# A change to a kernel

A Trainium2 kernel in raw Bass. Each change is traced through the code before it is run; then its result is given, and at the end why.

## The inputs

From the reference program:

~~~python
kernel_name = 'mk_xattn_seq_d1_seqx_r4_59fe81'
~~~

The reference program's inputs, by name, type and shape:

~~~text
x: float32 [2, 1024, 256]
ctx_1024: float32 [2, 77, 256]
L0_xattn_Wq_s: float32 [16, 256, 16]
L0_xattn_bq_s: float32 [16, 16]
L0_xattn_Wk_s: float32 [16, 256, 16]
L0_xattn_bk_s: float32 [16, 16]
L0_xattn_Wv_s: float32 [16, 256, 16]
L0_xattn_bv_s: float32 [16, 16]
L0_xattn_W1: float32 [256, 256]
L0_xattn_b1: float32 [256]
L0_xattn_g1: float32 [256]
L0_xattn_be1: float32 [256]
L0_xattn_Wq_c: float32 [16, 256, 16]
L0_xattn_bq_c: float32 [16, 16]
L0_xattn_Wk_c: float32 [16, 256, 16]
L0_xattn_bk_c: float32 [16, 16]
L0_xattn_Wv_c: float32 [16, 256, 16]
L0_xattn_bv_c: float32 [16, 16]
L0_xattn_W2: float32 [256, 256]
L0_xattn_b2: float32 [256]
L0_xattn_g2: float32 [256]
L0_xattn_be2: float32 [256]
L0_xattn_g3: float32 [256]
L0_xattn_be3: float32 [256]
L0_xattn_Wf1: float32 [256, 1024]
L0_xattn_bf1: float32 [1024]
L0_xattn_Wf2: float32 [1024, 256]
L0_xattn_bf2: float32 [256]
~~~

## The kernel

This version passes the check below. Parts that the changes do not touch are left out, as marked.

~~~python
from contextlib import ExitStack
import concourse.bass as bass
from concourse import mybir
ALU = mybir.AluOpType
ACT = mybir.ActivationFunctionType
AX = mybir.AxisListType
F32 = mybir.dt.float32
F32R = mybir.dt.float32r
BF16 = mybir.dt.bfloat16
P = 128
B, T, C, H, D = 2, 1024, 256, 16, 16
S_CTX = 77
FF = 4 * C
EPS = 1e-5
HI, LO = 0, 1
PASSES = [(HI, HI), (HI, LO), (LO, HI)]
KC = C // P
CHUNK = 512
CT = CHUNK // P
NCH = B * T // CHUNK
TILES = T // P
GH = 4
NG = B * H // GH
GW = GH * D
PARTS = 3
# ... lines 26 to 31 left out
BANK = 512
M_BANKS = 3
S_BANKS = 3
P_SLOTS = 3
BQ_S, BK_S, BQ_C, BK_C, G1, BE1, G2, BE2, G3, BE3, BF1 = 0, 2, 4, 6, 8, 10, 12, 14, 16, 18, 20
NCOLS = 20 + FF // P
# ... lines 38 to 44 stand in the diff
        self.steps = []
        for tiles in ([[0], [1], [2], [3], [4, 5], [6, 7]] if causal else [[0]]):
            off, pieces = 0, []
            for i in tiles:
                w = T - i * P if causal else T
                pieces.append((i, T - w, w, off))
                off += w
            self.steps.append((pieces, off))
        self.n_steps = len(self.steps)
        self.units = [(ui, h, k) for ui, (_, width) in enumerate(self.steps)
                      for h in range(GH) for k in range(-(-width // BANK))]
        self.chunks = []
        for t in range(TILES):
            keys_t = (t + 1) * P if causal else keys
            for s in range(0, keys_t, BANK):
# ... lines 60 to 67 stand in the diff
                out.append(at / total)
                at += c
            return out
        unit_at = spread([self.unit_width(u) + BANK for u in range(len(self.units))])
# ... lines 72 to 80 stand in the diff
            for u, (ui, h, k) in enumerate(self.units):
                while stream and stream[0][0] <= g + unit_at[u] + lead:
                    use(stream.pop(0)[1])
                self.pe.append(("score", g, u))
                if u + 1 == len(self.units) or self.units[u + 1][0] != ui:
                    if ui:
# ... lines 87 to 92 stand in the diff
        ui, _, k = self.units[u]
# ... lines 94 to 111 stand in the diff
    def masks(self, g, ui):
# ... lines 113 to 120 stand in the diff
    if not isinstance(value, int) or value > 0:
        eng.wait_ge(sem, value)
def build(nc, x, w_qkv, w_ctx, w_mid, w_f1, w_f2, ctx_t, cols, rows, out):
# ... lines 124 to 131 left out
    with ExitStack() as ctx:
        def sb(name, shape, dt=F32):
            return ctx.enter_context(nc.sbuf_tensor(name, shape, dt))
        def sem(name):
            return ctx.enter_context(nc.semaphore(name))
        xs = sb("xs", [P, NCH * CT, C])
        wmid = sb("wmid", [P, KC, 3 * C])
# ... lines 139 to 145 left out
        heads_out = arena_h[:, :].rearrange("p (g t) -> p g t", g=NG // 2)
        recips = sb("recips", [P, T])
        sums = sb("sums", [P, 2 * GH * T // P])
        n_qkv, n_ctx = KC * 3 * C, KC * 2 * C
# ... lines 150 to 161 stand in the diff
        max_b = sb("max_b", [P, 2, GH, 4])
        neg_m = sb("neg_m", [P, GH * TILES])
        neg_r = sb("neg_r", [P, GH * TILES])
        shift = sb("shift", [P, PARTS, GH * TILES], BF16)
        shift_t = sb("shift_t", [PARTS * GH * TILES, P], BF16)
        parts = sb("parts", [P, 4, PARTS, CHUNK], BF16)
        stats = sb("stats", [P, CT, 6])
# ... lines 169 to 174 stand in the diff
        q_stack = stacks[:, 0:5, :, :]
        k_self = stacks[:, 3:6, :, :]
        k_ctx = stacks[:, 5, :, :].rearrange("p h t -> p (h t)")[:, 0:NG * GH * S_CTX]\
            .rearrange("p (g h t) -> p g h t", g=NG, h=GH)
        probs = arena_p[:, :].rearrange("p (s h t) -> p s h t", s=P_SLOTS, h=GH)
        wf2r = sb("wf2r", [P, 2, FF // P, C], F32R)
# ... lines 181 to 183 left out
        def scratch(*shape):
            n = 1
            for s in shape:
                n *= s
            a = arena_p[:, at[0]:at[0] + n]
            at[0] += n
            names = "abcd"[:len(shape)]
            if len(shape) == 1:
# ... lines 192 to 198 stand in the diff
        ps = ctx.enter_context(nc.psum_tensor("ps", [P, 8, 512], F32))
        acc = ps[:, 6:8, :].rearrange("p b (j c) -> p (b j) c", c=C)
        out_region = ps[:, 6:8, :].rearrange("p b n -> p (b n)")
        def m_bank(use):
            return ps[:, S_BANKS + use % M_BANKS, :]
        x_in = [sem(f"x_in{n}") for n in range(NCH)]
        wqkv_in, col_in, row_in, ctx_in, mid_in, ff_in = (sem(n) for n in
# ... lines 206 to 209 left out
        bias_added = sem("bias_added")
        tp_full, tp_read = sem("tp_full"), sem("tp_read")
        ring_full = sem("ring_full")
        acc_full, acc_read = sem("acc_full"), sem("acc_read")
        split_a, split_v = sem("split_a"), sem("split_v")
        parts_out = [sem(f"parts_out{s}") for s in range(4)]
        wf1_halves, wf2_halves = sem("wf1_halves"), sem("wf2_halves")
# ... lines 217 to 219 left out
        class Sems:
            def __init__(self, pre, a):
                s = lambda name: sem(f"{pre}_{name}")
                self.q_in = [s(f"q_in{p}") for p in range(a.nb)]
                self.k_in = s("k_in")
                self.shift_in = [s(f"shift_in{p}") for p in range(a.nb)]
                self.v_set = s("v_set")
                self.max_full, self.max_read = s("max_full"), s("max_read")
                self.maxima = s("maxima")
                self.shift_step = s("shift_step")
                self.scores, self.exps = s("scores"), s("exps")
                self.masked = s("masked")
                self.pv = s("pv")
                self.out_copied = s("out_copied")
                self.heads_stored = s("heads_stored")
                self.heads_in = s("heads_in")
                self.recips_done = s("recips_done")
# ... lines 237 to 244 stand in the diff
                a_order.append(("w", 2 * NCH + n + 2))
        a_at = {key: i for i, key in enumerate(a_order)}
        U_KC, U_QC, U_H = 4 * NCH, 4 * NCH + 2, 4 * NCH + 2 + 2 * NCH
        def split_unit(u):
            if u < U_KC:
                n, s = divmod(u, 4)
                dst, c0 = (q_dram, BQ_S) if s < 2 else (k_dram, BK_S)
                hh = s % 2
            elif u < U_QC:
                hh = u - U_KC
# ... lines 255 to 257 left out
            else:
                n, hh = divmod(u - U_QC, 2)
                dst, c0 = qc_dram, BQ_C
            b, t0 = n // 2, (n % 2) * CHUNK
# ... lines 262 to 271 left out
        def _(sp):
# ... lines 273 to 299 left out
            def attention(a, s, lo, hi=None):
                def load_shift(g):
                    sp.wait_ge(s.max_read, a.use_at["shift", g] + 1)
                    for k in range(PARTS):
                        n = GH * TILES
                        dst = q_stack[ROWS + k:ROWS + k + 1, g % a.nb, :, :]
                        sp.dma_start(dst.rearrange("o h (i t) -> o (h i) t", t=P), shift_t[k * n:(k + 1) * n, :])\
                            .then_inc(s.shift_in[g % a.nb], 16)
                def load_heads(g):
                    if g % 2 == 0:
                        return
                    sp.wait_ge(s.heads_stored, 16 * (g + 1))
                    at_least(sp, s.heads_done, g // 2)
                    src = heads_dram[0 if a.causal else 1, g - 1:g + 1].rearrange("g h r t -> (g h) r t")
                    sp.dma_start(sums[:, :], src[:, D, :].rearrange("h (s c) -> h s c", c=sums.shape[1]))\
                        .then_inc(s.heads_in, 16)
                    sp.dma_start(heads_out[:, g // 2, :], src[:, 0:D, :]).then_inc(s.heads_in, 16)
                def spread_recips(g):
                    if g % 2 == 0:
                        return
                    sp.wait_ge(s.recips_done, g // 2 + 1)
                    dst = recip_dram[0 if a.causal else 1, g // 2]
                    sp.dma_start(dst.rearrange("h (s c) -> (h s) c", c=sums.shape[1]), sums[:, :])\
                        .then_inc(s.recips_stored, 16)
                    sp.wait_ge(s.recips_stored, 16 * (g // 2 + 1))
                    at_least(sp, s.heads_done, g // 2)
                    sp.dma_start(recips[:, :], dst.rearrange("h (o t) -> h o t", o=1).to_broadcast([2 * GH, D, T]))\
                        .then_inc(s.recips_in, 16)
# ... lines 328 to 337 stand in the diff
                        if a.causal and what[0] == NG - 3:
# ... lines 339 to 348 stand in the diff
            for u in range(U_QC):
                if u == 2 * NCH:
                    wait_parts(2 * NCH)
                    load_stacks(SELF, S1, 0)
                if u == 3 * NCH:
                    load_stacks(SELF, S1, 1)
                store_parts(u)
# ... lines 356 to 364 stand in the diff
                store_parts(U_QC + 2 * n)
                store_parts(U_QC + 2 * n + 1)
                if n == 1:
                    wait_parts(U_QC + NCH)
# ... lines 369 to 374 left out
            for n in range(NCH):
                for half in range(2):
                    sp.wait_ge(acc_read, 2 * a_at["f", n] + half + 1)
                    t0 = n * CT + 2 * half
                    sp.dma_start(out_d[:, t0:t0 + 2, :], xs[:, t0:t0 + 2, :]).then_inc(out_done, 16)
            sp.wait_ge(out_done, 16 * 2 * NCH)
        @block.gpsimd
        def _(pool):
            c = [0]
            def made(ins, n=1):
                ins.then_inc(consts, 1)
# ... lines 386 to 396 left out
            def ln_root(k):
                pool.wait_ge(ln_var, k + 1)
                pool.tensor_scalar(veps[:, k % 2, :], mean_var[:, k % 2, :, 1], EPS, None, ALU.add)\
                    .then_inc(ln_veps, 1)
                pool.wait_ge(ln_veps, k + 1)
                pool.tensor_tensor(rstd[:, k % 2, :], veps[:, k % 2, :], neghalf[:, :], ALU.pow)\
                    .then_inc(ln_rstd, 1)
            def add_bias(k):
                n = k % NCH
                r = (B1, B2, BF2)[k // NCH]
                pool.wait_ge(ln_done, CT * (k + 1))
                if k == 0:
                    pool.wait_ge(row_in, 16)
                for j in range(CT):
# ... lines 411 to 420 stand in the diff
                                 else 2 * a_at["vc", 0] + 2)
                    if a.causal:
                        at_least(pool, s.pv, a.n_steps * (g - 2))
# ... lines 424 to 428 left out
                    pool.tensor_copy(dst, src).then_inc(s.v_set, 1)
                def split_shift(g):
# ... lines 431 to 435 left out
                    pool.tensor_copy(shift[:, 0, :], neg_m[:, :]).then_inc(s.shift_step, 1)
# ... lines 437 to 440 left out
                    pool.tensor_copy(shift[:, 1, :], neg_r[:, :]).then_inc(s.shift_step, 1)
# ... lines 442 to 444 left out
                def mask(g, ui):
                    pool.wait_ge(s.exps, a.unit_index(g, ui + 1))
                    for i, q0, w, off in a.steps[ui][0]:
                        blk = probs[:, a.probs_slot(g, ui), :, off:off + P]
                        pool.affine_select(out=blk, in_=blk, compare_op=ALU.is_ge, fill=0.0, base=0,
                                           pattern=[[0, GH], [1, P]], channel_multiplier=-1).then_inc(s.masked, 1)
                set_v(0)
# ... lines 452 to 457 stand in the diff
                            set_v(what[0] + 1)
            made(pool.memset(v_group[:, :, :, :, D:32], 1.0))
            ln_root(0)
            for k in range(1, NCH):
                ln_root(k)
                add_bias(k - 1)
            add_bias(NCH - 1)
            pool.wait_ge(bias_added, NCH)
# ... lines 466 to 483 stand in the diff
                ln_root(k)
                add_bias(k)
        @block.scalar
        def _(act):
            def copy_norm(k):
                i, p = k, k % 2
                gcol, bcol = ((G1, BE1), (G2, BE2), (G3, BE3))[k // NCH]
                for kc in range(KC):
                    act.wait_ge(tp_full, 2 * i + kc + 1)
                    if kc == 0 and 2 <= k < NCH:
                        act.wait_ge(acc_full, 2 * a_at["v", k - 2] + 2)
                    if kc == 0 and NCH + 2 <= k < 2 * NCH:
                        act.wait_ge(ring_full, U_QC + 2 * (k - NCH - 2) + 2)
                    if kc == 0 and 2 * NCH + 2 <= k:
                        act.wait_ge(ring_full, U_H + 8 * (k - 2 * NCH - 2) + 8)
                        act.wait_ge(xn_low, KC * (k - 2 * NCH - 1))
                    if k >= 2 * NCH:
                        nc.scalar.activation(xn_r[:, HI, p, kc, :], ps[:, kc, :], ACT.Identity,
                                             scale=col[:, gcol + kc:gcol + kc + 1],
                                             bias=col[:, bcol + kc:bcol + kc + 1]).then_inc(xn_full, 1)
                    nc.scalar.activation(xn_t[:, p, kc, :], ps[:, kc, :], ACT.Identity,
                                         scale=col[:, gcol + kc:gcol + kc + 1],
                                         bias=col[:, bcol + kc:bcol + kc + 1]).then_inc(tp_read, 1)
            def split(u):
                width, c, _ = split_unit(u)
                src = ps[:, unit_bank(u), 0:width]
                act.wait_ge(ring_full, u + 1)
                at_least(act, split_v, 3 * (u - 2) + 3)
                nc.scalar.activation(full[:, u % 2, 0:width], src, ACT.Identity, bias=col[:, c:c + 1])\
                    .then_inc(split_a, 1)
                if u >= 4:
                    act.wait_ge(parts_out[u % 4], parts_landed(u - 4))
                nc.scalar.activation(parts[:, u % 4, 0, 0:width], src, ACT.Identity, bias=col[:, c:c + 1])\
                    .then_inc(split_a, 1)
# ... lines 518 to 585 left out
        def _(pe):
            def turn_norm(k):
                i, p = k, k % 2
                pe.wait_ge(ln_done, CT * (k + 1))
                for kc in range(KC):
                    at_least(pe, tp_read, 2 * (i - 1) + kc + 1)
                    for j in range(CT):
                        ins = nc.tensor.transpose(ps[:, kc, j * P:(j + 1) * P], xn[:, p, j, kc * P:(kc + 1) * P],
                                                  identf[:, :])
                    ins.then_inc(tp_full, 1)
            def ring_free(u):
                if u < U_KC:
                    n, c = divmod(u, 4)
                    if c in (1, 2) and n:
                        pe.wait_ge(acc_read, 2 * a_at["v", n - 1] + c)
                    elif c == 3 or c == 0 and n:
                        pe.wait_ge(split_a, 2 * (u - 3 if c else u - 1) + 2)
                elif u < U_QC:
                    if u == U_KC:
                        pe.wait_ge(split_a, 2 * U_KC)
                    else:
# ... lines 607 to 614 stand in the diff
                    pe.wait_ge(hid_done, u - 4 - U_H + 1)
            def project(u, k, weights, rhs, width):
                ring_free(u)
                for kc in range(KC):
                    ins = nc.tensor.matmul(ps[:, unit_bank(u), 0:width], weights(kc), rhs(kc),
                                           start=(kc == 0), stop=(kc == KC - 1))
                ins.then_inc(ring_full, 1)
            def rows_product(key, lhs_t, rhs, n_k):
                i = a_at[key]
                for half in range(2):
# ... lines 625 to 632 stand in the diff
                                                   stop=(k == n_k - 1))
                    ins.then_inc(acc_full, 1)
# ... lines 635 to 646 left out
            def context():
# ... lines 648 to 652 left out
                pe.wait_ge(acc_read, 2 * i)
                pe.wait_ge(split_a, 2 * U_QC)
                for b in range(B):
                    for kc in range(KC):
                        ins = nc.tensor.matmul(acc[0:S_CTX, 2 * b, :], ctxt[:, kc, b * S_CTX:(b + 1) * S_CTX],
                                               wctx[:, kc, C:2 * C], start=(kc == 0), stop=(kc == KC - 1))
                    ins.then_inc(acc_full, 1)
            def attention(a, s, lo, hi=None):
                def k_rows(n, g, h, lo, hi):
                    return (k_self[0:n, g % a.nb, h, lo:hi] if a.causal else k_ctx[0:n, g, h, lo:hi])
                def chunk(use, g, c):
                    t, h0, nh, s0, w = a.chunks[c]
                    if c == 0:
                        pe.wait_ge(s.q_in[g % a.nb], 16 * len(QP) * (1 + a.causal) * (g // a.nb + 1))
# ... lines 667 to 669 left out
                    for h in range(h0, h0 + nh):
                        o = (h - h0) * w
                        ins = nc.tensor.matmul(m_bank(use)[:, o:o + w],
                                               q_stack[0:ROWS, g % a.nb, h, t * P:(t + 1) * P],
                                               k_rows(ROWS, g, h, s0, s0 + w), start=True, stop=not diagonal)
                        if diagonal:
                            ins = nc.tensor.matmul(m_bank(use)[:, o + w - P:o + w], identb[:, :], maskb[:, :],
                                                   start=False, stop=True)
                    return ins
                def shift_rows(use, g):
# ... lines 680 to 685 stand in the diff
                    if u == 0:
                        pe.wait_ge(s.shift_in[g % a.nb], 16 * PARTS * (g // a.nb + 1))
                    at_least(pe, s.exps, unit - S_BANKS + 1)
                    for i, q0, w, off in a.steps[ui][0]:
                        lo, hi = max(off, k * BANK), min(off + w, (k + 1) * BANK)
                        if lo < hi:
                            keys = min(P, a.keys - i * P)
                            ins = nc.tensor.matmul(ps[0:keys, unit % S_BANKS, lo - k * BANK:hi - k * BANK],
# ... lines 694 to 696 left out
                    ins.then_inc(s.scores, 1)
                def product(g, ui):
                    if a.causal:
                        pe.wait_ge(s.masked, a.masks(g, ui))
                    else:
                        pe.wait_ge(s.exps, a.unit_index(g, ui + 1))
                    if ui == 0:
                        pe.wait_ge(s.v_set, g + 1 if a.causal else 1)
                        at_least(pe, s.out_copied, g)
                    slot = a.probs_slot(g, ui)
                    for i, q0, w, off in a.steps[ui][0]:
                        for bank in range(2):
                            lo, hi = max(q0, BANK * bank), BANK * (bank + 1)
# ... lines 710 to 712 left out
                            for h in range(GH):
                                v = v_group[0:a.kp, g % 3, i, h, :] if a.causal else v_group[0:a.kp, 0, g, h, :]
                                o = off + lo - q0
                                ins = nc.tensor.matmul(out_region[32 * h:32 * h + 32, lo:hi], v,
                                                       probs[0:a.kp, slot, h, o:o + hi - lo],
                                                       start=(i == 0), stop=last, skip_group_check=True)
                    ins.then_inc(s.pv, 1)
                for op, *what in a.pe[lo:hi]:
                    if op == "score":
# ... lines 722 to 732 stand in the diff
                turn_norm(k)
                if k:
                    qkv(k - 1)
            attention(SELF, S1, 0, SELF_EARLY[0])
# ... lines 737 to 740 left out
            pe.wait_ge(split_a, 2 * U_QC)
            pe.wait_ge(acc_read, 2 * a_at["vc", 0] + 2)
            pe.wait_ge(consts, 9)
            attention(SELF, S1, SELF_EARLY[6])
# ... lines 745 to 771 stand in the diff
            pe.wait_ge(S2.exps, NG * len(CROSS.units))
            pe.wait_ge(S2.out_copied, NG)
            pe.wait_ge(wf1_halves, 2)
            def feed_out(n):
                pe.wait_ge(hid_low, (FF // P) * (n + 1))
                if n == 0:
                    pe.wait_ge(wf2_halves, 2)
# ... lines 779 to 781 left out
            def hidden(n):
                k = 2 * NCH + n
                pe.wait_ge(xn_low, KC * (n + 1))
                for f in range(FF // P):
                    u = U_H + n * (FF // P) + f
# ... lines 787 to 798 stand in the diff
                if n + 1 < NCH:
                    turn_norm(2 * NCH + n + 1)
# ... lines 801 to 804 left out
        def _(dve):
            def ln_sums(k):
                n, p = k % NCH, k % 2
                at_least(dve, ln_var, k)
                at_least(dve, ln_done, CT * (k - 1))
                for j in range(CT):
                    nc.vector.bn_stats(stats[:, j, :], xs[:, n * CT + j, :]).then_inc(ln_stats, 1)
                dve.wait_ge(ln_stats, CT * (k + 1))
                for j in range(CT):
                    ins = nc.vector.bn_aggr(mean_var[:, p, j, :], stats[:, j, :])
                ins.then_inc(ln_var, 1)
            def ln_apply(k):
                n, p = k % NCH, k % 2
                dve.wait_ge(ln_rstd, k + 1)
                if 2 <= k < NCH or NCH + 2 <= k < 2 * NCH or 2 * NCH + 2 <= k:
                    dve.wait_ge(tp_full, 2 * (k - 2) + 2)
                for j in range(CT):
                    nc.vector.tensor_scalar(xn[:, p, j, :], xs[:, n * CT + j, :], mean_var[:, p, j, 0:1],
                                            rstd[:, p, j:j + 1], ALU.subtract, ALU.mult).then_inc(ln_done, 1)
            def split(u):
                width, _, _ = split_unit(u)
                p, f = parts[:, u % 4, :, 0:width], full[:, u % 2, 0:width]
                r = rest[:, u % 2, 0:width]
                dve.wait_ge(split_a, 2 * u + 2)
                nc.vector.tensor_tensor(r, f, p[:, 0, :], ALU.subtract).then_inc(split_v, 1)
                dve.wait_ge(split_v, 3 * u + 1)
                nc.vector.tensor_copy(p[:, 1, :], r).then_inc(split_v, 1)
                dve.wait_ge(split_v, 3 * u + 2)
                nc.vector.tensor_tensor(p[:, 2, :], r, p[:, 1, :], ALU.subtract).then_inc(split_v, 1)
            def add_v(n):
                b, i0 = n // 2, (n % 2) * CT
                for half in range(2):
                    dve.wait_ge(acc_full, 2 * a_at["v", n] + half + 1)
                    for j in (2 * half, 2 * half + 1):
                        dst = v_self[:, 4 * b:4 * b + 4, i0 + j, :]
# ... lines 840 to 854 stand in the diff
                    t, h0, nh, s0, w = a.chunks[c]
                    p = g % 2
# ... lines 857 to 860 left out
                    nc.vector.tensor_reduce(dst, m_bank(use)[:, 0:nh * w].rearrange("p (h w) -> p h w", h=nh),
                                            AX.X, ALU.max).then_inc(s.max_read, 1)
                    if c + 1 == len(a.chunks):
                        dve.wait_ge(s.max_read, use + 1)
# ... lines 865 to 867 left out
                def shift_rows(use, g):
                    if g:
# ... lines 870 to 875 stand in the diff
                    dve.wait_ge(s.heads_in, 32 * (g // 2 + 1))
                    nc.vector.reciprocal(sums[:, :], sums[:, :]).then_inc(s.recips_done, 1)
                def divide_heads(g):
                    if g % 2 == 0:
                        return
                    dve.wait_ge(s.recips_in, 16 * (g // 2 + 1))
# ... lines 882 to 902 stand in the diff
                if n + 1 < NCH:
                    dve.wait_ge(x_in[n + 1], 16)
                    ln_sums(n + 1)
# ... lines 906 to 920 left out
            for b in range(B):
                dve.wait_ge(acc_full, 2 * a_at["vc", 0] + b + 1)
                nc.vector.tensor_tensor(v_ctx[:, 4 * b:4 * b + 4, :],
# ... lines 924 to 945 stand in the diff
                for kc in range(KC):
                    dve.wait_ge(tp_read, 2 * k + kc + 1)
                    nc.vector.tensor_tensor(xn_r[:, LO, k % 2, kc, :], xn_t[:, k % 2, kc, :],
                                            xn_r[:, HI, k % 2, kc, :], ALU.subtract).then_inc(xn_low, 1)
            def hidden_low_halves(n, fs):
                for f in fs:
                    u = n * (FF // P) + f
# ... lines 953 to 965 stand in the diff
                    ln_apply(2 * NCH + n + 1)
                    hidden_low_halves(n, range(4, FF // P))
# ... lines 968 to 1001 left out
~~~

## The check

Each version is built for the chip and then run in the instruction-level simulator with its race detector on. The run must end, and the outputs must be finite and agree with the reference within bounds. A version can fail by a data race, a semaphore race, a deadlock, NaN or inf, wrong values, a read of memory that it has not written, or a refusal by the build. The simulator fills memory that was never written with NaN and refuses most reads of bytes that still belong to an earlier tile. The race detector takes semaphore waits and drains, with what follows from them, as order. Queue order serves between TensorE's matmuls and transposes, except in the row-tile case below; on another engine it does not order a compute instruction's write after an earlier compute instruction's read, whatever the distance. It also counts as data races, when nothing orders them, two engines on one PSUM bank and 32-partition quadrant, reads included; two matmuls from different row tiles of one tiling mode into one bank and quadrant; and two Pool instructions in which different Q7 cores both read or both write the same 16 partitions, the cores being counted from each operand's start partition. A wait on an engine's compute instruction covers its earlier compute instructions. Most reads of SBUF or PSUM bytes last written under another tensor's name are refused, padding included.

## Change 1, to the kernel above

~~~diff
--- before.py
+++ after.py
@@ -38,7 +38,7 @@
 BV_S, B1, BV_C, B2, BF2 = range(5)
 W1, WQ_C, W2 = 0, C, 2 * C
 class Attention:
-    def __init__(self, causal, keys, buffers, lead, gap):
+    def __init__(self, causal, keys, buffers, lead, gap, rows):
         self.causal, self.keys, self.nb = causal, keys, buffers
         self.kt = -(-keys // P)
         self.kp = min(P, keys)
@@ -60,8 +60,13 @@
                 w = min(BANK, keys_t - s)
                 nh = min(BANK // w, GH)
                 self.chunks += [(t, h, nh, s, w) for h in range(0, GH, nh)]
-        self.order(lead, gap)
-    def order(self, lead, gap):
+        if causal:
+            ends = [max(u for u, (ui, _, _) in enumerate(self.units) if ui == step) for step in (2, 3, 5)]
+            self.moves = dict(zip(("loaded", "inverted", "divided"), ((1, u) for u in ends)))
+        else:
+            self.moves = {"loaded": (2, 4), "inverted": (2, 6), "divided": (3, 2)}
+        self.order(lead, gap, rows)
+    def order(self, lead, gap, rows):
         def spread(costs):
             total, at, out = sum(costs), 0.0, []
             for c in costs:
@@ -72,9 +77,14 @@
         chunk_at = spread([nh * w + 64 for _, _, nh, _, w in self.chunks])
         stream = [(g + chunk_at[c], ("chunk", g, c)) for g in range(NG) for c in range(len(self.chunks))]
         stream += [(g + 1 + gap, ("shift", g)) for g in range(NG)]
+        for n, (first, second, normed) in enumerate(rows):
+            stream += [(first + lead, ("rows", n, 0)), (second + lead, ("rows", n, 1)), (normed + lead, ("norm", n))]
         stream.sort(key=lambda e: e[0])
         self.pe, self.uses = [], []
         def use(what):
+            if what[0] == "norm":
+                self.pe.append(what)
+                return
             self.pe.append(("m", len(self.uses)))
             self.uses.append(what)
         for g in range(NG):
@@ -87,6 +97,8 @@
                         self.pe.append(("product", g, ui - 1))
                     elif g:
                         self.pe.append(("product", g - 1, self.n_steps - 1))
+        for _, what in stream:
+            use(what)
         self.pe.append(("product", NG - 1, self.n_steps - 1))
         self.use_at = {what: i for i, what in enumerate(self.uses)}
     def unit_width(self, u):
@@ -94,18 +106,11 @@
         return min(BANK, self.steps[ui][1] - k * BANK)
     def unit_index(self, g, ui):
         return g * len(self.units) + sum(u[0] < ui for u in self.units)
-    def lagging(self, g, u, step, lag):
-        if self.causal:
-            return g - 1 if g and self.step_end(g, u) == step else None
-        return g - lag if u + 1 == len(self.units) and g >= lag else None
-    def loaded(self, g, u):
-        return self.lagging(g, u, 2, 2)
-    def inverted(self, g, u):
-        return self.lagging(g, u, 3, 3)
-    def divided(self, g, u):
-        return self.lagging(g, u, 5, 4)
-    def left(self, lag):
-        return range(NG - (1 if self.causal else lag), NG)
+    def behind(self, what, g, u):
+        lag, unit = self.moves[what]
+        return g - lag if g >= lag and u == unit else None
+    def left(self, what):
+        return range(NG - self.moves[what][0], NG)
     def step_end(self, g, u):
         ui = self.units[u][0]
         return ui if u + 1 == len(self.units) or self.units[u + 1][0] != ui else None
@@ -113,8 +118,8 @@
         return self.kt * g + sum(len(pieces) for pieces, _ in self.steps[:ui + 1])
     def probs_slot(self, g, ui):
         return (self.n_steps * g + ui) % P_SLOTS
-SELF = Attention(True, T, buffers=3, lead=1.35, gap=0.12)
-CROSS = Attention(False, S_CTX, buffers=5, lead=2.3, gap=0.5)
+SELF = Attention(True, T, buffers=3, lead=1.35, gap=0.12, rows=[(6.8, 6.9, 7.15), (7.3, 7.4, 7.6)])
+CROSS = Attention(False, S_CTX, buffers=5, lead=2.3, gap=0.5, rows=[(6.5, 6.7, 7.2), (7.3, 7.5, 7.9)])
 SELF_EARLY = [14, 18, 22, 26, 30, 36, 44]
 CROSS_EARLY = [12, 16]
 def at_least(eng, sem, value):
@@ -150,12 +155,16 @@
         wqkv = arena_h[:, 0:n_qkv].rearrange("p (k n) -> p k n", k=KC)
         wctx = arena_h[:, n_qkv:n_qkv + n_ctx].rearrange("p (k n) -> p k n", k=KC)
         ctxt = arena_h[:, n_qkv + n_ctx:n_qkv + n_ctx + KC * B * S_CTX].rearrange("p (k n) -> p k n", k=KC)
-        arena_v = sb("arena_v", [P, NG * TILES * GW])
+        with ExitStack() as self_only:
+            arena_v = self_only.enter_context(nc.sbuf_tensor("arena_v", [P, NG * TILES * GW], F32))
+        wf1_low = sb("wf1_low", [P, KC, FF], F32R)
+        sb("wf2_place", [P, FF // P, C])
         v_self = arena_v[:, :].rearrange("p (g i c) -> p g i c", g=NG, i=TILES)
         wf1 = arena_v[:, 0:KC * FF].rearrange("p (k n) -> p k n", k=KC)
         wf2 = arena_v[:, KC * FF:2 * KC * FF].rearrange("p (k n) -> p k n", k=FF // P)
         v_ctx = sb("v_ctx", [S_CTX, NG, GW])
-        wf1r = sb("wf1r", [P, 2, KC, FF], F32R)
+        wf1_high = sb("wf1_high", [P, KC, FF], F32R)
+        wf1r = (wf1_high[:, :, :], wf1_low[:, :, :])
         v_group = sb("v_group", [P, 3, TILES, GH, 32])
         out_t = sb("out_t", [P, T])
         max_a = sb("max_a", [P, 2, GH, TILES])
@@ -169,6 +178,7 @@
         mean_var = sb("mean_var", [P, 2, CT, 2])
         veps = sb("veps", [P, 2, CT])
         rstd = sb("rstd", [P, 2, CT])
+        xn = sb("xn", [P, 2, CT, C])
         with ExitStack() as attention_only:
             stacks = attention_only.enter_context(nc.sbuf_tensor("stacks", [ROWS_S, 6, GH, T], BF16))
             arena_p = attention_only.enter_context(nc.sbuf_tensor("arena_p", [P, P_SLOTS * GH * T], F32))
@@ -192,7 +202,6 @@
                 return a
             return a.rearrange("p (" + " ".join(names) + ") -> p " + " ".join(names),
                                **{k: s for k, s in zip(names, shape)})
-        xn = scratch(2, CT, C)
         xn_t = scratch(2, KC, CHUNK)
         full = scratch(2, CHUNK)
         rest = scratch(2, CHUNK)
@@ -237,8 +246,7 @@
                 self.recips_stored, self.recips_in = s("recips_stored"), s("recips_in")
                 self.heads_done = s("heads_done")
         S1, S2 = Sems("self", SELF), Sems("cross", CROSS)
-        a_order = [("v", n) for n in range(NCH)] + [("vc", 0)] + [("w", NCH + n) for n in range(NCH)]
-        a_order += [("w", 2 * NCH), ("w", 2 * NCH + 1)]
+        a_order = [("v", n) for n in range(NCH)] + [("vc", 0)] + [("w", NCH + n) for n in range(2, NCH)]
         for n in range(NCH):
             a_order.append(("f", n))
             if n + 2 < NCH:
@@ -328,10 +336,14 @@
                 for op, *what in a.pe[lo:hi]:
                     if op == "m" and a.uses[what[0]][0] == "shift":
                         load_shift(a.uses[what[0]][1])
-                    if op == "score" and a.loaded(*what) is not None:
-                        load_heads(a.loaded(*what))
-                    if op == "score" and a.inverted(*what) is not None:
-                        spread_recips(a.inverted(*what))
+                    if op == "score" and a.behind("loaded", *what) is not None:
+                        load_heads(a.behind("loaded", *what))
+                    if op == "score" and a.behind("inverted", *what) is not None:
+                        spread_recips(a.behind("inverted", *what))
+                    if a.causal and op == "score" and what[0] == NG - 1 and a.step_end(*what) == 1:
+                        sp.wait_ge(S1.v_set, NG)
+                        sp.dma_start(wf1, w_f1.rearrange("(k p) n -> p k n", p=P)).then_inc(ff_in, 16)
+                        sp.dma_start(wf2, w_f2.rearrange("(k p) n -> p k n", p=P)).then_inc(ff_in, 16)
                     if op == "score" and what[1] + 1 == len(a.units):
                         if what[0] + a.nb < NG:
                             load_stacks(a, s, what[0] + a.nb)
@@ -339,10 +351,11 @@
                             sp.wait_ge(S1.scores, len(a.units) * (NG - 2))
                             load_blocks(kc_dram, k_ctx.rearrange("p g h t -> p (g h) t"), KP, slice(0, NG), S2.k_in)
                 if hi is None:
-                    for g in a.left(3):
-                        if g in a.left(2):
+                    for g in range(NG):
+                        if g in a.left("loaded"):
                             load_heads(g)
-                        spread_recips(g)
+                        if g in a.left("inverted"):
+                            spread_recips(g)
             def wait_parts(units):
                 for slot in range(4):
                     sp.wait_ge(parts_out[slot], parts_landed(max(u for u in range(units) if u % 4 == slot)))
@@ -356,9 +369,6 @@
             load_stacks(SELF, S1, 2)
             wait_parts(U_QC)
             attention(SELF, S1, 0)
-            sp.wait_ge(S1.v_set, NG)
-            sp.dma_start(wf1, w_f1.rearrange("(k p) n -> p k n", p=P)).then_inc(ff_in, 16)
-            sp.dma_start(wf2, w_f2.rearrange("(k p) n -> p k n", p=P)).then_inc(ff_in, 16)
             for n in range(NCH):
                 if n == NCH - 1:
                     attention(CROSS, S2, 0, CROSS_EARLY[-1])
@@ -411,10 +421,10 @@
                     xt = xs[:, n * CT + j, :]
                     ins = pool.tensor_tensor(xt, xt, row[:, r, :], ALU.add)
                 ins.then_inc(bias_added, 1)
-            def weight_halves(halves, w, done):
-                pool.tensor_copy(halves[:, HI], w).then_inc(done, 1)
+            def weight_halves(high, low, w, done):
+                pool.tensor_copy(high, w).then_inc(done, 1)
                 pool.wait_ge(done, 1)
-                pool.tensor_tensor(halves[:, LO], w, halves[:, HI], ALU.subtract).then_inc(done, 1)
+                pool.tensor_tensor(low, w, high, ALU.subtract).then_inc(done, 1)
             def attention(a, s):
                 def set_v(g):
                     pool.wait_ge(acc_read, 2 * a_at["v", 1 + 2 * (g // (NG // B))] + 2 if a.causal
@@ -452,6 +462,8 @@
                 for op, *what in a.pe:
                     if op == "m" and a.uses[what[0]] == ("chunk", a.uses[what[0]][1], len(a.chunks) - 1):
                         split_shift(a.uses[what[0]][1])
+                    if op == "norm":
+                        ln_root((NCH if a.causal else 2 * NCH) + what[0])
                     if op == "score" and a.causal and a.step_end(*what) is not None:
                         mask(what[0], a.step_end(*what))
                         if a.step_end(*what) == 0 and what[0] + 1 < NG:
@@ -466,18 +478,17 @@
             made(pool.memset(k_self[ROWS:ROWS_S, :, :, :], 1.0))
             pool.wait_ge(consts, 9)
             attention(SELF, S1)
-            for k in (NCH, NCH + 2):
-                ln_root(k)
-                ln_root(k + 1)
-                add_bias(k)
-                add_bias(k + 1)
+            add_bias(NCH)
+            add_bias(NCH + 1)
+            ln_root(NCH + 2)
+            ln_root(NCH + 3)
+            add_bias(NCH + 2)
+            add_bias(NCH + 3)
             attention(CROSS, S2)
             pool.wait_ge(ff_in, 32)
-            weight_halves(wf1r, wf1, wf1_halves)
-            ln_root(2 * NCH)
-            ln_root(2 * NCH + 1)
+            weight_halves(*wf1r, wf1, wf1_halves)
             pool.wait_ge(S2.pv, CROSS.n_steps * NG)
-            weight_halves(wf2r, wf2, wf2_halves)
+            weight_halves(wf2r[:, HI], wf2r[:, LO], wf2, wf2_halves)
             add_bias(2 * NCH)
             add_bias(2 * NCH + 1)
             for k in range(2 * NCH + 2, 3 * NCH):
@@ -607,8 +618,8 @@
                         pe.wait_ge(acc_read, 2 * a_at["v", NCH - 1] + 1)
                 elif u < U_H:
                     n, hh = divmod(u - U_QC, 2)
-                    if hh:
-                        pe.wait_ge(acc_read, 2 * a_at["w", NCH + min(n + 2, NCH - 1)] + 1)
+                    if hh and n >= 2:
+                        pe.wait_ge(acc_read, 2 * a_at["w", 2 * NCH - 1] + 1)
                     if n:
                         pe.wait_ge(split_a, 2 * (u - 2) + 2)
                 elif u - 4 >= U_H:
@@ -625,8 +636,8 @@
                     at_least(pe, acc_read, 2 * (i - 1) + half + 1)
                     if key[0] == "v":
                         pe.wait_ge(split_a, 2 * (4 * key[1] + 1 + half) + 2)
-                    if half == 0 and key == ("w", 2 * NCH - 1):
-                        pe.wait_ge(split_a, 2 * (U_QC + 1) + 2)
+                    if half == 0 and key == ("w", NCH + 2):
+                        pe.wait_ge(split_a, 2 * (U_QC + 3) + 2)
                     for j in (2 * half, 2 * half + 1):
                         for k in range(n_k):
                             ins = nc.tensor.matmul(acc[:, j, :], lhs_t(k, j), rhs(k), start=(k == 0),
@@ -680,6 +691,17 @@
                     pe.wait_ge(s.shift_step, 5 * (g + 1))
                     dst = m_bank(use).bitcast(BF16)[0:PARTS * GH * TILES, 0:P]
                     return nc.tensor.transpose(dst, shift[:, :, :].rearrange("p a b -> p (a b)"), identb[:, :])
+                def rows(use, n, half):
+                    pe.wait_ge(s.heads_done, KC)
+                    if a.causal and n == 0:
+                        pe.wait_ge(mid_in, 16)
+                    w0 = W1 if a.causal else W2
+                    for j in range(2):
+                        t0 = n * CHUNK + (2 * half + j) * P
+                        for kc in range(KC):
+                            ins = nc.tensor.matmul(m_bank(use)[:, j * C:(j + 1) * C], heads_out[:, kc, t0:t0 + P],
+                                                   wmid[:, kc, w0:w0 + C], start=(kc == 0), stop=(kc == KC - 1))
+                    return ins
                 def score(g, u):
                     ui, h, k = a.units[u]
                     unit = len(a.units) * g + u
@@ -722,11 +744,11 @@
                         score(*what)
                     elif op == "product":
                         product(*what)
-                    else:
+                    elif op == "m":
                         use = what[0]
                         kind, *of = a.uses[use]
                         at_least(pe, s.max_read, use - M_BANKS + 1)
-                        {"chunk": chunk, "shift": shift_rows}[kind](use, *of)\
+                        {"chunk": chunk, "shift": shift_rows, "rows": rows}[kind](use, *of)\
                             .then_inc(s.max_full, 1)
             pe.wait_ge(consts, 7)
             for k in range(NCH):
@@ -745,27 +767,29 @@
             pe.wait_ge(S1.max_read, len(SELF.uses))
             pe.wait_ge(S1.exps, NG * len(SELF.units))
             pe.wait_ge(S1.out_copied, NG)
-            pe.wait_ge(mid_in, 16)
             def heads_product(k, s, w0):
                 b, t0 = k % NCH // 2, k % 2 * CHUNK
                 pe.wait_ge(s.heads_done, KC * (b + 1))
                 rows_product(("w", k), lambda kc, j: heads_out[:, KC * b + kc, t0 + j * P:t0 + (j + 1) * P],
                              lambda kc: wmid[:, kc, w0:w0 + C], KC)
-            heads_product(NCH, S1, W1)
-            heads_product(NCH + 1, S1, W1)
-            for n in range(NCH):
+            def qc(n):
                 k = NCH + n
-                if n == NCH - 1:
-                    attention(CROSS, S2, 0, CROSS_EARLY[0])
-                turn_norm(k)
-                if n + 2 < NCH:
-                    heads_product(k + 2, S1, W1)
-                if n == NCH - 1:
-                    attention(CROSS, S2, CROSS_EARLY[0], CROSS_EARLY[1])
                 pe.wait_ge(tp_read, 2 * k + 2)
                 for hh in range(2):
                     project(U_QC + 2 * n + hh, k, lambda kc: wmid[:, kc, WQ_C + hh * P:WQ_C + (hh + 1) * P],
                             lambda kc: xn_t[:, k % 2, kc, :], CHUNK)
+            turn_norm(NCH)
+            turn_norm(NCH + 1)
+            qc(0)
+            qc(1)
+            heads_product(NCH + 2, S1, W1)
+            heads_product(NCH + 3, S1, W1)
+            turn_norm(NCH + 2)
+            qc(2)
+            attention(CROSS, S2, 0, CROSS_EARLY[0])
+            turn_norm(NCH + 3)
+            attention(CROSS, S2, CROSS_EARLY[0], CROSS_EARLY[1])
+            qc(3)
             pe.wait_ge(split_a, 2 * U_H)
             attention(CROSS, S2, CROSS_EARLY[1])
             pe.wait_ge(S2.max_read, len(CROSS.uses))
@@ -787,12 +811,10 @@
                     ring_free(u)
                     terms = [(kc, hw, hx) for kc in range(KC) for hw, hx in PASSES]
                     for i, (kc, hw, hx) in enumerate(terms):
-                        ins = nc.tensor.matmul(ps[:, 2 + u % 4, :], wf1r[:, hw, kc, f * P:(f + 1) * P],
+                        ins = nc.tensor.matmul(ps[:, 2 + u % 4, :], wf1r[hw][:, kc, f * P:(f + 1) * P],
                                                xn_r[:, hx, k % 2, kc, :], start=(i == 0),
                                                stop=(i == len(terms) - 1))
                     ins.then_inc(ring_full, 1)
-            heads_product(2 * NCH, S2, W2)
-            heads_product(2 * NCH + 1, S2, W2)
             turn_norm(2 * NCH)
             for n in range(NCH):
                 hidden(n)
@@ -840,15 +862,15 @@
                         ins = nc.vector.tensor_tensor(dst, acc[:, j, :].rearrange("p (g c) -> p g c", g=4),
                                                       row[:, BV_S, :].rearrange("p (g c) -> p g c", g=4), ALU.add)
                     ins.then_inc(acc_read, 1)
+            def add_half(bank, n, half):
+                xt = xs[:, n * CT + 2 * half:n * CT + 2 * half + 2, :]
+                return nc.vector.tensor_tensor(xt, bank, xt, ALU.add)
             def add_rows(key, n, bias_k):
                 i = a_at[key]
                 dve.wait_ge(bias_added, bias_k + 1)
                 for half in range(2):
                     dve.wait_ge(acc_full, 2 * i + half + 1)
-                    t0 = n * CT + 2 * half
-                    xt = xs[:, t0:t0 + 2, :]
-                    nc.vector.tensor_tensor(xt, acc[:, 2 * half:2 * half + 2, :], xt, ALU.add)\
-                        .then_inc(acc_read, 1)
+                    add_half(acc[:, 2 * half:2 * half + 2, :], n, half).then_inc(acc_read, 1)
                 dve.wait_ge(acc_read, 2 * i + 2)
             def attention(a, s, lo, hi=None):
                 def chunk(use, g, c):
@@ -870,6 +892,13 @@
                         dve.wait_ge(s.shift_in[(g - 1) % a.nb], 16 * PARTS * ((g - 1) // a.nb + 1))
                     src = m_bank(use).bitcast(BF16)[0:PARTS * GH * TILES, 0:P]
                     nc.vector.tensor_copy(shift_t[:, :], src).then_inc(s.max_read, 1)
+                def rows(use, n, half):
+                    norm = (NCH if a.causal else 2 * NCH) + n
+                    dve.wait_ge(bias_added, norm - NCH + 1)
+                    add_half(m_bank(use).rearrange("p (j c) -> p j c", c=C), n, half).then_inc(s.max_read, 1)
+                    if half:
+                        dve.wait_ge(s.max_read, use + 1)
+                        ln_sums(norm)
                 def invert_sums(g):
                     if g % 2 == 0:
                         return
@@ -882,21 +911,25 @@
                     o = heads_out[:, g // 2, :]
                     nc.vector.tensor_tensor(o, o, recips[:, :], ALU.mult).then_inc(s.heads_done, 1)
                 for op, *what in a.pe[lo:hi]:
-                    if op == "score" and a.inverted(*what) is not None:
-                        invert_sums(a.inverted(*what))
-                    if op == "score" and a.divided(*what) is not None:
-                        divide_heads(a.divided(*what))
+                    if op == "score" and a.behind("inverted", *what) is not None:
+                        invert_sums(a.behind("inverted", *what))
+                    if op == "score" and a.behind("divided", *what) is not None:
+                        divide_heads(a.behind("divided", *what))
+                    if op == "norm":
+                        ln_apply((NCH if a.causal else 2 * NCH) + what[0])
                     if op != "m":
                         continue
                     use = what[0]
                     kind, *of = a.uses[use]
                     dve.wait_ge(s.max_full, use + 1)
-                    {"chunk": chunk, "shift": shift_rows}[kind](use, *of)
-                if hi is None:
-                    for g in a.left(4):
-                        if g in a.left(3):
-                            invert_sums(g)
-                        divide_heads(g)
+                    {"chunk": chunk, "shift": shift_rows, "rows": rows}[kind](use, *of)
+                if hi is None and len(a.left("divided")) > 1:
+                    for g in a.left("divided"):
+                        if g < NG - 2:
+                            if g in a.left("inverted"):
+                                invert_sums(g)
+                            divide_heads(g)
+                return invert_sums, divide_heads
             dve.wait_ge(x_in[0], 16)
             ln_sums(0)
             for n in range(NCH):
@@ -924,22 +957,24 @@
                                         acc[0:S_CTX, 2 * b, :].rearrange("p (g c) -> p g c", g=4),
                                         row[0:S_CTX, BV_C, :].rearrange("p (g c) -> p g c", g=4), ALU.add)\
                     .then_inc(acc_read, 1)
-            attention(SELF, S1, SELF_EARLY[5])
+            invert_sums, divide_heads = attention(SELF, S1, SELF_EARLY[5])
             dve.wait_ge(S1.pv, SELF.n_steps * NG)
-            for n in range(NCH + 2):
-                if n == NCH:
-                    attention(CROSS, S2, 0, CROSS_EARLY[0])
-                if n == NCH + 1:
-                    attention(CROSS, S2, CROSS_EARLY[0], CROSS_EARLY[1])
-                if n < NCH:
-                    add_rows(("w", NCH + n), n, n)
-                    ln_sums(NCH + n)
-                if n >= 2:
-                    for u in range(2):
-                        split(U_QC + 2 * (n - 2) + u)
-                if n < NCH:
-                    ln_apply(NCH + n)
-            attention(CROSS, S2, CROSS_EARLY[1])
+            invert_sums(NG - 1)
+            for u in range(2):
+                split(U_QC + u)
+            divide_heads(NG - 1)
+            for u in range(2, 4):
+                split(U_QC + u)
+            for n in range(2, NCH):
+                add_rows(("w", NCH + n), n, n)
+                ln_sums(NCH + n)
+                ln_apply(NCH + n)
+            for u in range(4, 6):
+                split(U_QC + u)
+            attention(CROSS, S2, 0, CROSS_EARLY[1])
+            for u in range(6, 8):
+                split(U_QC + u)
+            invert_sums, divide_heads = attention(CROSS, S2, CROSS_EARLY[1])
             dve.wait_ge(S2.pv, CROSS.n_steps * NG)
             def xn_low_half(n):
                 k = 2 * NCH + n
@@ -953,13 +988,14 @@
                     dve.wait_ge(hid_done, u + 1)
                     nc.vector.tensor_tensor(hid_r[:, LO, f, :], full[:, (U_H + u) % 2, :], hid_r[:, HI, f, :],
                                             ALU.subtract).then_inc(hid_low, 1)
-            for n in range(2):
-                add_rows(("w", 2 * NCH + n), n, NCH + n)
-                ln_sums(2 * NCH + n)
-                ln_apply(2 * NCH + n)
             xn_low_half(0)
+            invert_sums(NG - 1)
             for n in range(NCH):
-                if n and n + 1 < NCH:
+                if n == 0:
+                    hidden_low_halves(n, range(0, 4))
+                    divide_heads(NG - 1)
+                    hidden_low_halves(n, range(4, FF // P))
+                elif n + 1 < NCH:
                     add_rows(("w", 2 * NCH + n + 1), n + 1, NCH + n + 1)
                     ln_sums(2 * NCH + n + 1)
                     hidden_low_halves(n, range(0, 4))
~~~

### Trace

1. The hunks, in order.
   - Attention: `rows` argument, a `moves` table replacing `lagging`, and stream entries ("rows", n, half) and ("norm", n), with a flush after the loop.
   - SBUF: `arena_v` is freed early, with `wf1_low` and `wf2_place` over it; `wf1_high` is separate; `xn` leaves the scratch and gets its own tensor.
   - `a_order`: w4, w5, w8, w9 dropped.
   - SP: `behind`, wf1/wf2 loads moved into SELF, new tail loop.
   - Pool: `weight_halves` signature, `ln_root` at "norm", reordered middle.
   - PE: `ring_free`, the `rows_product` wait, `rows`, the middle order, w8/w9 removed.
   - DVE: `add_half`, `rows`, "norm", explicit inverts and divides of g=7, reordered splits.

2. Constants: NCH=4, NG=8, U_KC=16, U_QC=18, U_H=26. The `a_order` indices are v0..v3 = 0..3, vc = 4, w6 = 5, w7 = 6, f0 = 7, w10 = 8.

3. Do `wf1_low` and `arena_v` collide? `arena_v` holds 4096 floats (16 KiB). `wf1_low` and `wf2_place` are 8 KiB each and take that place, so `wf1_low` lies exactly on `wf1`, and `wf2` lies on the unwritten `wf2_place`. Pool copies w to high, waits `done` 1, then writes low = w - high. Each element is read and written at its own address, and the first copy's read is covered by the wait. `wf1` and `wf2` are written and read under `arena_v`; PE reads `wf1_low` after `wf1_halves` 2. Names agree. Space: 8 KiB less for wf1r, 8 KiB more for `xn`, net zero.

4. Can the weight DMA overwrite `v_self` too early? SP issues it at g=7, step 1, after `sp.wait_ge(S1.v_set, NG)`. Pool's `set_v(7)` stands at g=6, step 0, so the count arrives, and all reads of `v_self` are behind it. Closed.

5. Scratch shift: `xn_t`, `full` and `rest` move 2048 floats lower in `arena_p`; the start is left out. Can probs now overwrite `full` or `rest` sooner?
   - SELF: a group has 1+2+4+4+5+6+8+8 = 38 chunks and shift(0) is op 38. DVE's `attention(SELF, S1, SELF_EARLY[5])` starts at 36, after its splits. Score(0,0) waits `shift_in`, fed by the DVE copy at op 38, so every split precedes any probs write.
   - CROSS: 20 m-ops come before the first score (8+8 chunks, one shift, three chunks). Use 19 waits `max_read` 17, so DVE has done use 16, which follows splits 24 and 25. PE also waits `split_a` 52. Safe for any slot.

6. `xn` written inside attention: ln_apply(4) and ln_apply(5) have no `tp_full` wait. The readers were turn_norm(2) and (3). DVE has already waited on S1.max_full from much later PE instructions, which covers them. For k=8 and 9 the readers are turn_norm(6) and (7), ahead of late CROSS uses on PE. ln_apply(6) waits tp_full 10 and ln_apply(7) waits 12: turn_norm(4) and (5), both issued before the heads products.

7. SELF rows. Keys are 8.15, 8.25, norm 8.5, then 8.65, 8.75, norm 8.95; shift(7) is 8.12, still before score(7,0) at 8.35. PE waits `heads_done` 2: divide(1) and divide(3), the latter at g=4. Both n=0 and n=1 are batch 0, so `heads_out[:, 0:2]` with t0 up to 896 is right. Bank reuse waits `max_read` use-2. The j=1 start clears bits after the j=0 group ended, which is harmless: by the Trainium skill's PSUM page `first_mm` clears bits, not data. DVE has one PSUM input and one SBUF input, which is legal. `ln_sums` follows a wait on `max_read` use+1, covering both halves.

8. Norm cycle? DVE at norm waits for Pool, Pool for masks of earlier scores, and those for PE ops before the norm; none needs a later DVE use. `ln_sums(5)` needs ln_done 16; `ln_sums(6)` needs ln_var 6 and ln_done 20. The rstd, mean_var and veps slots are separated by these waits and by ln_rstd.

9. Bias order. Rows in SELF wait bias_added 1 and 2 (4 is present). CROSS rows wait 5 and 6, which Pool gives in add_bias(4) and (5) before CROSS; these wait ln_done 20 and 24. DVE's w6 and w7 wait 3 and 4. `ln_root` order stays 4,5,6,7,8,9.

10. Middle PE order. qc(0) and qc(1), odd units: the old waits match bank 6, the first acc half; it is free because PE waits S1.out_copied 8. u=21 waits split_a 40 (unit 19). w6 half 0 waits split_a 44, unit 21. u=23 waits acc_read 13, w7's half 0. u=25 waits split_a 48. rows_product w6 asks acc_read 9 and 10, reached after vc. f0 asks 13 and 14, reached after w7. No removed w8 or w9 count is still asked for.

11. DVE against that: invert(7), splits 18 and 19, divide(7), splits 20 and 21, w6, w7, splits 22 and 23, CROSS 0..16, splits 24 and 25. Heads products need heads_done 4, given by divide(7); SP's tail does load(7) then spread(7). SP loads shift(0) of CROSS before store 24; DVE copies it before split 24. No cycle among the printed engines. ACT's order of copy_norm(6) against splits 20 and 21 is left out: PE now needs split 21 before turn_norm(6), where before it needed only split 19. A lagged ACT loop would hang; that line is unseen and the verdict does not rest on it.

12. CROSS moves: load(3) at (5,4), invert at (5,6), divide at (6,2), rows from (6,4). product(3) is at the end of g=4, before load(3). load(5) at (7,4) needs heads_done 2, given at (6,2). Leftovers: DVE divides 5 (already inverted at (7,6)) and skips 6 and 7; SP loads and spreads 7. DVE inverts 7 after xn_low_half(0) and divides it amid the hidden halves. PE's turn_norm(8) needs ln_done 36 and ACT, so the xn_low_half wait is met. `sums` and `recips` reuse is guarded by heads_done 3.

13. Can CROSS head loads overwrite SELF heads still being read? load_heads(1) waits S2.heads_stored 32, which follows CROSS products behind w6 and w7 on PE. Closed. Final phase: hidden units use banks 2..5 after S2.max_read and S2.exps; f0 uses banks 6 and 7 after out_copied.

14. Weighing: no fault was found in the printed lines. The riskiest access is `wf1_low` written over `wf1`, closed by `pool.wait_ge(done, 1)` and by identical addresses; next are the earlier `full`/`rest` overlaps, closed by `max_read`. The remaining doubt is the unseen ACT order, which would show as a hang. The forecast is a pass.

Verdict before the run: it passes the check (chance of passing: 77 in 100).

### Result

The version passed the check.

## Why change 1 passed

A near version failed with a data race:

~~~text
RaceCondition: Single-core race (core 0)
WRITE(v_ctx) without proper synchronization with prior op READ(arena_v) which is Pool instruction #39, but this WRITE is only synchronized with Pool instructions through #29.
Prior Instruction I-501 :  PL TensorCopy wait:S[acc_read]>=4 out=[dt.float32@v_group_set:[[3072, 128], [32, 32], [1, 16]]] in=[dt.float32@arena_v_set:[[4096, 128], [1, 512]]]  update:S[self_v_set]++1
Current Instruction I-6163 : DVE TensorTensor wait:S[acc_full]>=9 out=[dt.float32@v_ctx_set:[[512, 77], [1, 256]]] in=[dt.float32@ps_set+3072:[[4096, 77], [1, 256]], dt.float32@row_set+512:[[1280, 77], [1, 256]]] op=AluOpType.add  update:S[acc_read]++1
~~~

From that version to this one:

~~~diff
--- before.py
+++ after.py
@@ -158,10 +158,10 @@
         with ExitStack() as self_only:
             arena_v = self_only.enter_context(nc.sbuf_tensor("arena_v", [P, NG * TILES * GW], F32))
+        wf1_low = sb("wf1_low", [P, KC, FF], F32R)
+        sb("wf2_place", [P, FF // P, C])
         v_self = arena_v[:, :].rearrange("p (g i c) -> p g i c", g=NG, i=TILES)
         wf1 = arena_v[:, 0:KC * FF].rearrange("p (k n) -> p k n", k=KC)
         wf2 = arena_v[:, KC * FF:2 * KC * FF].rearrange("p (k n) -> p k n", k=FF // P)
         v_ctx = sb("v_ctx", [S_CTX, NG, GW])
-        wf1_low = sb("wf1_low", [P, KC, FF], F32R)
-        sb("wf2_place", [P, FF // P, C])
         wf1_high = sb("wf1_high", [P, KC, FF], F32R)
         wf1r = (wf1_high[:, :, :], wf1_low[:, :, :])
~~~

The easiest place to break was what follows the early release of `arena_v`. It holds NG·TILES·GW = 8·8·64 = 4096 floats per partition. The next tensors are now `wf1_low` (KC·FF = 2048 floats) and `wf2_place` (8·256 = 2048). Together they fill that range exactly, so `v_ctx` starts beyond it. `wf2_place` is never accessed, and `wf1_low` is first written by Pool's own subtraction, after `pool.wait_ge(done, 1)` and long after the last `set_v`.

In the near version `v_ctx` was allocated first after the release. Its 8·64 = 512 floats took the start of `arena_v`. The message names the pair: I-501, the Pool `tensor_copy` of `set_v` (wait acc_read>=4, that is `v` 1), reads floats 0 to 511. I-6163, the DVE add into `v_ctx` (acc_full>=9, that is 2·4+1), writes the first 256 of them on 77 partitions. DVE was synchronized with Pool only through #29, while the read is #39.

The message supplies the rule: a write to bytes another engine reads needs a synchronization chain covering that read. Here the allocation order keeps the two tensors apart, so none is needed.

The weight loads into the arena are ordered by `sp.wait_ge(S1.v_set, NG)`.

On a chip. No chip run of this version is shown, and a pass in the simulator leaves that open.

The trace in hindsight. The forecast was right. Step 3 decided it: 8 KiB plus 8 KiB fill the 16 KiB arena. It never named `v_ctx`, the tensor that this order keeps out, so the real risk is closed only by implication.

Step 5 is false where it says "shift(0) is op 38". Its key is 1.12, and 0.12·20864 ≈ 2504. Five chunks of group 1 start below that (0, 576, 1152, 1728, 2176), so the op is 43, which fits SELF_EARLY's 44. It is still at or after 36, so the conclusion stands.

Step 10's bank 6 rests on the unseen `unit_bank`. Step 11's doubt about the ScalarE order lay in left-out lines; the pass settles it in the simulator.

To carry over. When a tensor's space is released early so that others overlay it, list in allocation order what lands on it. For each such tensor, check that its first write to the bytes they share is ordered after every earlier access to those bytes under the old name, by any engine.
